# A change to a kernel

A Trainium2 kernel in raw Bass. Each change is traced through the code before it is run; then its result is given, and at the end why.

## The inputs

From the reference program:

~~~python
kernel_name = 'mk_cond_resid_d4_seqx_r4_b0f486'
~~~

The reference program's inputs, by name, type and shape:

~~~text
x: float32 [4, 512, 256]
cond_1024: float32 [4, 256]
L0_cond_w_q: float32 [256, 256]
L0_cond_b_q: float32 [256]
L0_cond_w_k: float32 [256, 256]
L0_cond_b_k: float32 [256]
L0_cond_w_v: float32 [256, 256]
L0_cond_b_v: float32 [256]
L0_cond_w_o: float32 [256, 256]
L0_cond_b_o: float32 [256]
L0_cond_w_f1: float32 [256, 1024]
L0_cond_b_f1: float32 [1024]
L0_cond_w_f2: float32 [1024, 256]
L0_cond_b_f2: float32 [256]
L0_cond_w_ada: float32 [256, 1536]
L0_cond_b_ada: float32 [1536]
L1_cond_W_z: float32 [256, 256]
L1_cond_U_z: float32 [256, 256]
L1_cond_C_z: float32 [256, 256]
L1_cond_b_z: float32 [256]
L1_cond_W_r: float32 [256, 256]
L1_cond_U_r: float32 [256, 256]
L1_cond_C_r: float32 [256, 256]
L1_cond_b_r: float32 [256]
L1_cond_W: float32 [256, 256]
L1_cond_U: float32 [256, 256]
L1_cond_C: float32 [256, 256]
L1_cond_b: float32 [256]
L2_cond_W_router: float32 [8, 512]
L2_cond_router_bias: float32 [8]
L2_cond_s_w1: float32 [2, 512, 256]
L2_cond_s_w3: float32 [2, 512, 256]
L2_cond_s_w2: float32 [2, 256, 512]
L2_cond_r_w1: float32 [8, 256, 256]
L2_cond_r_w2: float32 [8, 256, 256]
L3_cond_gate_w: float32 [768, 4]
L3_cond_gate_b: float32 [4]
L3_cond_time_w: float32 [256, 8]
L3_cond_time_b: float32 [8]
L3_cond_ew1: float32 [4, 256, 1024]
L3_cond_eb1: float32 [4, 1024]
L3_cond_ew2: float32 [4, 1024, 256]
L3_cond_eb2: float32 [4, 256]
L3_cond_sw1: float32 [256, 1024]
L3_cond_sb1: float32 [1024]
L3_cond_sw2: float32 [1024, 256]
L3_cond_sb2: float32 [256]
~~~

## The kernel

This version passes the check below. Parts that the changes do not touch are left out, as marked.

~~~python
import math
from contextlib import ExitStack
import concourse.bass as bass
from concourse import mybir
import numpy as np
ALU = mybir.AluOpType
ACT = mybir.ActivationFunctionType
AX = mybir.AxisListType
F32 = mybir.dt.float32
F32R = mybir.dt.float32r
BF16 = mybir.dt.bfloat16
F16 = mybir.dt.float16
I32 = mybir.dt.int32
P = 128
B, S, D = 4, 512, 256
NT = S // P
H = 16
HD = D // H
FF = 1024
EPS = 1e-7
EPS2 = EPS * EPS
MAX_TANH = float(np.float32(1.0 - 1e-5))
ATANH_MAX = float(np.arctanh(np.float64(np.float32(1.0 - 1e-5))))
# ... lines 24 to 33 stand in the diff
N_SHARED, N_ROUTED = 2, 8
HID_S, HID_R = 512, 256
PRODUCTS = ((0, 0), (0, 1), (1, 0))
WN = 2 * FF + FF // P * D
L2_SHAPES = ((N_SHARED, 2, HID_S), (N_SHARED, 2, HID_S), (N_SHARED, HID_S // P, D), (N_ROUTED, 2, HID_R), (N_ROUTED, HID_R // P, D))
L2_COLS = sum(e * k * n for e, k, n in L2_SHAPES)
def piece_of(w, at, n):
    return w[0][:, at:at + n] if at < WN else w[1][:, at - WN:at - WN + n]
def parts_of(w, n):
    at = sum(e * k * c for e, k, c in L2_SHAPES[:n])
    e, k, c = L2_SHAPES[n]
    return piece_of(w, at, e * k * c).rearrange("p (e k c) -> p e k c", e=e, k=k)
def vector_columns(dve, step, ready, done, at):
    count = {"step": 0, "ready": 0, "done": 0}
    def link(ins):
        count["step"] += 1
        ins.then_inc(step, 1)
        dve.wait_ge(step, at("step", count["step"]))
    def ask(ins):
        count["ready"] += 1
        ins.then_inc(ready, 1)
        dve.wait_ge(ready, at("ready", count["ready"]))
    def answered():
        count["done"] += 1
        dve.wait_ge(done, at("done", count["done"]))
    def newton(y, v, t):
        answered()
        link(dve.tensor_tensor(t, y, y, ALU.mult))
        link(dve.scalar_tensor_tensor(t, t, -0.5, v, ALU.mult, ALU.mult))
        link(dve.scalar_tensor_tensor(y, t, 1.5, y, ALU.add, ALU.mult))
    def clamp(ss, root, out, t):
        ask(dve.tensor_scalar(ss, ss, EPS2, None, ALU.max))
        newton(root, ss, t)
        link(dve.tensor_scalar(out, root, ATANH_MAX, 1.0, ALU.mult, ALU.min))
    return link, ask, answered, newton, clamp, count
def scalar_columns(act, step, ready, done, at):
    count = {"step": 0, "ready": 0}
    def arrive():
        count["ready"] += 1
        act.wait_ge(ready, at("ready", count["ready"]))
    def rsqrt(dst, src, tmp):
        arrive()
        count["step"] += 1
        act.activation(tmp, src, ACT.Ln).then_inc(step, 1)
        act.wait_ge(step, at("step", count["step"]))
        act.activation(dst, tmp, ACT.Exp, scale=-0.5).then_inc(done, 1)
    return arrive, rsqrt, count
def norm_columns(dve, columns, c, BS, MV):
    link, ask, answered, newton, _clamp, _count = columns
# ... lines 83 to 120 left out
def project_to_heads(nc, x, cond_t, w_qkv, b_qkv, w_ada, b_ada, ada, X, QKV, HF, C, ident):
    W = B * NT
    with ExitStack() as ctx:
        def sb(name, shape, dt=F32):
            return ctx.enter_context(nc.sbuf_tensor(name, shape, dt))
        def sem(name):
            return ctx.enter_context(nc.semaphore(name))
# ... lines 128 to 133 left out
        UT = sb("u_t", [P, NT, 2, P])
        SQ = sb("squares_qkv", [P, 2, 3 * D])
# ... lines 136 to 138 left out
        SSH = sb("head_ss", [P, W, 3 * H])
        HR = sb("head_rsqrt", [P, W, 3 * H])
        HT = sb("head_tmp", [P, W, 3 * H])
        LT = sb("log_tmp", [P, W, 3 * H])
        T3 = sb("qkv_cols", [P, 4, 3 * W])
        JKA = sb("junk_act", [P, D])
        PS = ctx.enter_context(nc.psum_tensor("ps_qkv", [P, 8, 512], F32))
        loads, cond_in = sem("loads"), sem("cond_in")
        cond_ready, ada_mm, ada_done = sem("cond_ready"), sem("ada_mm"), sem("ada_done")
        dve_step, act_step, cols_ready, cols_done = sem("dve_step"), sem("act_step"), sem("cols_ready"), sem("cols_done")
# ... lines 149 to 153 left out
        def c(n):
            return C[:, n, :]
        def at(kind, n):
            return n
        def parts(j):
            return ((0, 512, 2 + 2 * (j % 2)), (512, 768, 3 + 2 * (j % 2)))
        with nc.Block() as block:
# ... lines 161 to 201 left out
            def _(act):
                act.preload_act_table_set("natural_log_exp_and_others")
                arrive, rsqrt, count = scalar_columns(act, act_step, cols_ready, cols_done, at)
                norm_scalars(act, arrive, rsqrt, cols_done, c)
                act.sem_inc(raw_copied, 1)
                for i in range(B):
# ... lines 208 to 215 left out
                    for j in range(NT):
                        act.wait_ge(qkv_mm, i * NT + j + 1)
                        for a, z, bk in parts(j):
                            ins = act.activation(flat_qkv[:, bass.ds(i * NT + j, 1), a:z], PS[:, bk:bk + 1, 0:z - a], ACT.Copy)
# ... lines 220 to 229 left out
            def _(dve):
# ... lines 231 to 235 left out
                link, ask, answered, newton, clamp, count = columns
                for n in range(W):
                    ins = dve.bn_stats(BS[:, n, :], X[:, n, :])
# ... lines 239 to 250 left out
                for m in (1, 4):
                    dve.tensor_scalar(ada[:, :, m, :], ada[:, :, m, :], 1.0, None, ALU.add).then_inc(cond_ready, 1)
                dve.wait_ge(cond_ready, 3)
                for i in range(B):
                    for j in range(NT):
                        tile = bass.ds(i * NT + j, 1)
                        u = U[:, j:j + 1, :]
                        dve.scalar_tensor_tensor(u, X[:, tile, :], MV[:, 0, tile], ada[:, bass.ds(i, 1), 1, :],
                                                 ALU.subtract, ALU.mult).then_inc(centred, 1)
                    for j in range(NT):
                        tile = bass.ds(i * NT + j, 1)
                        u = U[:, j:j + 1, :]
                        dve.wait_ge(centred, i * NT + j + 1)
                        dve.scalar_tensor_tensor(u, u, C[:, 18, tile], ada[:, bass.ds(i, 1), 0, :],
# ... lines 265 to 267 left out
                clamp(c(7), c(8), c(19), c(16))
                def sum_squares(i, j):
                    dve.wait_ge(qkv_sq, i * NT + j + 1)
                    dve.tensor_reduce(SSH[:, bass.ds(i * NT + j, 1), :].rearrange("p a h -> p (a h)"),
                                      SQ[:, j % 2, :].rearrange("p (h d) -> p h d", d=HD), AX.X, ALU.add).then_inc(sq_summed, 1)
                for i in range(B):
                    for j in range(NT):
                        tile = bass.ds(i * NT + j, 1)
                        dve.wait_ge(raw_copied, i * NT + j + 2)
                        dve.scalar_tensor_tensor(flat_qkv[:, tile, :], flat_qkv[:, tile, :], C[:, 19, tile],
                                                 bias_qkv[:].unsqueeze(1), ALU.mult, ALU.add).then_inc(qkv_out, 1)
# ... lines 279 to 281 left out
                dve.wait_ge(sq_summed, W + 1)
                def by_head(t):
                    return t[:].rearrange("p n (t h) -> p (n t) h", h=H)
                link(dve.tensor_reduce(T3[:, 0, :], by_head(SSH), AX.X, ALU.add))
                ask(dve.tensor_scalar(T3[:, 0, :], T3[:, 0, :], EPS2, None, ALU.max))
                ask(dve.tensor_scalar(SSH[:], SSH[:], EPS2, None, ALU.max))
                newton(T3[:, 1, :], T3[:, 0, :], T3[:, 2, :])
                link(dve.tensor_scalar(T3[:, 1, :], T3[:, 1, :], ATANH_MAX, 1.0, ALU.mult, ALU.min))
                link(dve.tensor_scalar(T3[:, 1, :], T3[:, 1, :], TO_HEADS, None, ALU.mult))
# ... lines 291 to 297 stand in the diff
        def sem(name):
            return ctx.enter_context(nc.semaphore(name))
# ... lines 300 to 317 stand in the diff
        HT = sb("o_tmp", [P, NT, H])
# ... lines 319 to 588 stand in the diff
        def sb(name, shape, dt=F32):
            return ctx.enter_context(nc.sbuf_tensor(name, shape, dt))
        def sem(name):
            return ctx.enter_context(nc.semaphore(name))
        W1 = [sb(f"w_f1_{n}", [P, 2, FF], F32R) for n in ("high", "low")]
        W2 = [sb(f"w_f2_{n}", [P, FF // P, D], F32R) for n in ("high", "low")]
        bias_f1 = sb("bias_f1", [P, FF])
        bias_f2 = sb("bias_f2", [P, D])
        X1 = sb("x1", [P, W, D])
        X2 = sb("x2", [P, NT, D])
        U = XU
        US = sb("u_clamped", [P, NT, D])
        UT = [sb(f"u_ff_t_{n}", [P, NT, 2, P], F32R) for n in ("high", "low")]
# ... lines 602 to 606 left out
        BS = sb("bn_ff", [P, W, 6])
        MV = sb("mean_var_ff", [P, 2, W])
        JKA = sb("junk_act_ff", [P, FF])
        JKV = sb("junk_dve_ff", [P, NT, D])
        PS = ctx.enter_context(nc.psum_tensor("ps_ff", [P, 8, 512], F32))
        loads = sem("loads_ff")
        dve_step, act_step, cols_ready, cols_done = sem("dve_step_f"), sem("act_step_f"), sem("cols_ready_f"), sem("cols_done_f")
        gained, dotted, scaled, moved, counted = (
            sem("gained"), sem("dotted"), sem("scaled"), sem("moved"), sem("counted"))
# ... lines 616 to 622 left out
        def c(n):
            return C[:, n, :]
        def at(kind, n):
            return n
        def bank(n, a=0, z=512):
            return PS[:, n, a:z]
        with nc.Block() as block:
            @block.sync
            def _(sp):
                for dst, src in ((F1, w_f1), (F2, w_f2)):
                    sp.dma_start(dst, src.rearrange("(k p) n -> p k n", p=P)).then_inc(loads, 16)
                for dst, src in ((bias_f1, b_f1), (bias_f2, b_f2)):
# ... lines 635 to 637 left out
            def _(pe):
# ... lines 639 to 683 left out
            def _(act):
                act.preload_act_table_set("natural_log_exp_and_others")
                arrive, rsqrt, count = scalar_columns(act, act_step, cols_ready, cols_done, at)
                def squares(i, j, rows, column, before):
                    act.wait_ge(squared, i * NT + j + before + 1)
                    act.activation(JKA[:, 0:rows.shape[-1]], rows, ACT.Square,
                                   accum_out=C[:, column, bass.ds(i * NT + j, 1)]).then_inc(squared, 1)
# ... lines 691 to 748 left out
            def _(dve):
# ... lines 750 to 752 left out
                def mobius(r, A, src, gain, squared_before):
# ... lines 754 to 759 left out
                    else:
                        for i in range(B):
# ... lines 762 to 765 left out
                            for j in range(NT):
                                tile = bass.ds(i * NT + j, 1)
                                dve.wait_ge(gained, i * NT + j + 1)
                                dve.scalar_tensor_tensor(JKV[:, j:j + 1, :], src[:, tile, :], 1.0, A[:, tile, :], ALU.mult, ALU.mult,
                                                         accum_out=C[:, 16, tile]).then_inc(dotted, 1)
# ... lines 771 to 821 left out
                for i in range(B):
# ... lines 823 to 827 left out
                    def add_bias(j):
                        dve.wait_ge(h_mm, i * NT + j + 1)
                        for n in range(2):
                            dve.tensor_tensor(HB[:, j, n * 512:n * 512 + 512], bank(2 * (j % 2) + n),
                                              bias_f1[:, n * 512:n * 512 + 512], ALU.add).then_inc(h_out, 1)
                    def copy_out(j):
                        dve.wait_ge(ff_mm, i * NT + j + 1)
                        dve.tensor_copy(FO[:, bass.ds(i * NT + j, 1), :], PS[:, j:j + 1, 0:D]).then_inc(ff_copied, 1)
                    for j in range(NT - 1):
                        add_bias(j)
                    for j in range(NT):
                        dve.wait_ge(h_high, i * NT + j + 1)
                        dve.tensor_tensor(HTR[1][:, j % 2, :], PS[:, 4:6, :].rearrange("p a b -> p (a b)"),
                                          HTR[0][:, j % 2, :].bitcast(F32), ALU.subtract).then_inc(h_low, 1)
                        if j == 0:
                            add_bias(NT - 1)
# ... lines 844 to 846 left out
                    dve.wait_ge(squared, (i + 1) * NT + 2 * W + 1)
                clamp(c(7), c(8), c(19), c(16))
                dve.wait_ge(ff_copied, W + 1)
                for i in range(B):
                    for j in range(NT):
                        tile = bass.ds(i * NT + j, 1)
                        dve.scalar_tensor_tensor(FO[:, tile, :], FO[:, tile, :], C[:, 19, tile], bias_f2[:].unsqueeze(1),
# ... lines 854 to 856 left out
                for i in range(B):
                    def add_input(j):
                        dve.wait_ge(moved, i * NT + j + W + 1)
                        dve.tensor_tensor(X2[:, j:j + 1, :], X2[:, j:j + 1, :], X[:, bass.ds(i * NT + j, 1), :], ALU.add).then_inc(x_out, 1)
# ... lines 861 to 867 left out
            def _(pool):
                for n, (w, (high, low)) in enumerate(((F1, W1), (F2, W2))):
                    pool.wait_ge(w_high, n + 1)
                    pool.tensor_tensor(low[:], w, high[:].bitcast(F32), ALU.subtract).then_inc(w_low, 1)
def hyperbolic_block(nc, x, cond_t, w_qkv, b_qkv, w_o, b_o, w_f1, b_f1, w_f2, b_f2, w_ada, b_ada, XT, ident, ident_bf):
    with ExitStack() as held:
        def sb(name, shape):
            return held.enter_context(nc.sbuf_tensor(name, shape, F32))
        X = sb("x_tokens", [P, B * NT, D])
        ada = sb("ada", [P, B, 6, D])
        C = sb("cols", [P, 24, B * NT])
        squared = held.enter_context(nc.semaphore("squared"))
# ... lines 880 to 886 stand in the diff
    NEXT_BLOCKS = L2_COLS // NEXT
    with ExitStack() as ctx:
        def sb(name, shape, dt=F32):
            return ctx.enter_context(nc.sbuf_tensor(name, shape, dt))
        def sem(name):
            return ctx.enter_context(nc.semaphore(name))
        Wf = sb("w_x_sb", [P, 2, 3 * D])
        Wx = sb("w_x_parts", [P, 3, 2, 3 * D], BF16)
        XP = sb("x_parts", [P, 2, 3, 2, CH * B], BF16)
        XR = sb("x_rest", [P, 2, CH * B])
# ... lines 897 to 918 left out
        WN = sb("next_weights", [P, 2, NEXT // 2])
        PS = ctx.enter_context(nc.psum_tensor("gate_sums", [P, 2, 3, 512], F32))
# ... lines 921 to 934 left out
        N, BODY = 2 * CH, 8 * CH
# ... lines 936 to 940 left out
        with nc.Block() as block:
            @block.sync
            def _(sp):
# ... lines 944 to 956 left out
            def _(pe):
# ... lines 958 to 982 left out
                def share(out, g, value, last=False):
                    parts, part = value
# ... lines 985 to 1000 left out
                for s in range(S):
                    half, t = s // CH % 2, s % CH
# ... lines 1003 to 1062 left out
                def link(ins):
                    count[0] += 1
                    ins.then_inc(prep, 1)
                    dve.wait_ge(prep, count[0])
# ... lines 1067 to 1187 left out
        def sb(name, shape, dt=F32):
            return ctx.enter_context(nc.sbuf_tensor(name, shape, dt))
        def sem(name):
            return ctx.enter_context(nc.semaphore(name))
# ... lines 1192 to 1210 left out
        PS = ctx.enter_context(nc.psum_tensor("ps2", [P, 8, 512], F32))
        OUT, PAIR, GATE = 0, 2, 6
        r_in, x_high, x_split, h_full, h_high = sem("router_in"), sem("x_high_2"), sem("x_split_2"), sem("h_full"), sem("h_high")
        step, rows_ready, logit_mm, scored = sem("router_step"), sem("rows_ready"), sem("logit_mm"), sem("scored")
# ... lines 1215 to 1333 left out
                def link(ins):
                    count[0] += 1
                    ins.then_inc(step, 1)
                    dve.wait_ge(step, count[0])
# ... lines 1338 to 1438 left out
        def sb(name, shape, dt=F32):
            return ctx.enter_context(nc.sbuf_tensor(name, shape, dt))
        def sem(name):
            return ctx.enter_context(nc.semaphore(name))
# ... lines 1443 to 1460 left out
        AT = sb("g_places", [B, TOP_K, NE])
# ... lines 1462 to 1476 left out
        PS = ctx.enter_context(nc.psum_tensor("ps3", [P, 8, 512], F32))
        w_in = [sem("e_weights_0"), sem("e_weights_1")]
        b_in, g_in = sem("e_biases"), sem("g_in")
        step, routed, route_mm, route_act = sem("g_step"), sem("routed"), sem("route_mm"), sem("route_act")
# ... lines 1481 to 1484 left out
        first_mm, activated, h_ready, second_mm, weighted, summed, stored = (
            sem("first_mm3"), sem("activated_s"), sem("hidden_ready3"), sem("second_mm3"), sem("weighted"),
            sem("summed"), sem("stored"))
# ... lines 1488 to 1504 left out
        def tokens(f, b):
            return XT[:, f, 0:XT_COLS].rearrange("p (t b) -> p b t", b=B)[:, b, :]
# ... lines 1507 to 1625 left out
                def link(ins):
                    count[0] += 1
                    ins.then_inc(step, 1)
                    dve.wait_ge(step, count[0])
# ... lines 1630 to 1744 left out
        ident = ctx.enter_context(nc.sbuf_tensor("ident", [P, P], F32))
        ident_bf = ctx.enter_context(nc.sbuf_tensor("ident_bf", [P, P], BF16))
# ... lines 1747 to 1779 left out
        both = np.concatenate([own(prefix + routed), own(prefix + shared)[None]])
# ... lines 1781 to 1807 left out
~~~

## The check

Each version is built for the chip and then run in the instruction-level simulator with its race detector on. The run must end, and the outputs must be finite and agree with the reference within bounds. A version can fail by a data race, a semaphore race, a deadlock, NaN or inf, wrong values, a read of memory that it has not written, or a refusal by the build. The simulator fills memory that was never written with NaN and refuses most reads of bytes that still belong to an earlier tile.

## Change 1, to the kernel above

~~~diff
--- before.py
+++ after.py
@@ -24,10 +24,6 @@
 def beta(a, b):
     return math.exp(math.lgamma(a) + math.lgamma(b) - math.lgamma(a + b))
 TO_HEADS = beta(HD / 2, 0.5) / beta(D / 2, 0.5)
-SLOTS = 8
-Q_SLOTS = ((0, 0, 1, 2), (0, 4, 1, 1), (1, 2, 1, 2), (1, 6, 1, 1), (2, 5, 2, 2))
-K_SLOTS = ((0, 0, 2, 2), (0, 5, 1, 1), (1, 1, 2, 2), (1, 7, 1, 1), (2, 4, 2, 2))
-L0_DVE_STEPS = 18
 CH = 16
 XT_COLS = B * S
 TOP_K = 2
@@ -291,7 +287,8 @@
                 newton(HR[:], SSH[:], HT[:])
                 link(dve.scalar_tensor_tensor(by_head(HF), by_head(HR), ATANH_MAX,
                                               T3[:, 1, :].unsqueeze(2).broadcast_to([P, 3 * W, H]), ALU.mult, ALU.min))
-def attend(nc, w_o, b_o, ada, X, QKV, HF, C, XU, ident, ident_bf, squared):
+def attend(nc, w_o, b_o, ada, X, QKV, HF, C, XU, ident, squared):
+    G = B * 16
     with ExitStack() as ctx:
         def sb(name, shape, dt=F32):
             return ctx.enter_context(nc.sbuf_tensor(name, shape, dt))
@@ -300,18 +297,13 @@
         Wo = sb("w_o_sb", [P, 2, D])
         bias_o = sb("bias_o", [P, D])
         UT = sb("attn_t", [P, NT, 2, P])
-        QS, R1 = (sb(name, [P, 2 * H, HD])[:] for name in ("qk_scaled", "qk_rest"))
-        JKA = sb("junk_attn", [P, D])
-        JKV = sb("junk_dve_attn", [P, 2, D])
-        PT = [sb(f"qk_parts_{n}", [P, 3, 2 * H, HD], BF16) for n in range(2)]
-        ST = sb("qk_stack", [P, 2 * H, SLOTS, HD], BF16)
-        QKT = sb("qk_t", [P, 2 * H, S], BF16)
-        VP = sb("v_ones", [P, NT, H, 32])
+        JKV = sb("junk_dve_attn", [P, 3, D])
+        mask = sb("head_mask", [P, 2])
+        QT = sb("q_t", [P, 2, 2, S])
+        KT = sb("k_t", [P, 2, 2, 2, S])
+        VP = sb("v_ones", [P, 2, NT, H, 32])
         PR = sb("probs", [P, 4, 2, S])
         OT = sb("o_t", [P, 4, S])
-        SQ = PR[:, 1, :, :].rearrange("p c t -> p (c t)").rearrange("p (j d) -> p j d", j=NT)
-        OV = PR[:, 0, :, :].rearrange("p c t -> p (c t)").rearrange("p (j h d) -> p j h d", j=NT, h=H)
-        AT = sb("tangent", [P, NT, D])
         SSH = sb("o_ss", [P, NT, H])
         HR = sb("o_rsqrt", [P, NT, H])
         OF = sb("o_factor", [P, NT, H])
@@ -319,270 +311,327 @@
         LT = sb("o_log", [P, NT, H])
         RS = sb("row_recip", [P, NT, H])
         PS = ctx.enter_context(nc.psum_tensor("ps_attn", [P, 8, 512], F32))
-        loads, v_cleared = sem("loads_o"), sem("v_cleared")
-        cut_step = sem("cut_step")
+        loads, v_cleared, mask_ready = sem("loads_o"), sem("v_cleared"), sem("mask_ready")
         dve_step, act_step, cols_ready, cols_done = sem("dve_step_a"), sem("act_step_a"), sem("cols_ready_a"), sem("cols_done_a")
-        stacked, stack_turned = sem("stacked"), sem("stack_turned")
-        stack_copied_v, stack_copied_a = sem("stack_copied_v"), sem("stack_copied_a")
+        qk_scaled, qk_turned, q_copied, k_copied, v_scaled = (
+            sem("qk_scaled"), sem("qk_turned"), sem("q_copied"), sem("k_copied"), sem("v_scaled"))
         scores_mm, probs_ready, pv_mm = sem("scores_mm"), sem("probs_ready"), sem("pv_mm")
         o_copied, o_turned, o_out, o_sq = sem("o_copied"), sem("o_turned"), sem("o_out"), sem("o_sq")
         attn_in, attn_turned, attn_copied = sem("attn_in"), sem("attn_turned"), sem("attn_copied")
         attn_mm, attn_out, gained, dotted = sem("attn_mm"), sem("attn_out"), sem("gained_a"), sem("dotted_a")
         def bank(n, a=0, z=512):
             return PS[:, n, a:z]
-        def bank_bf(n):
-            return PS[:, n, :].bitcast(BF16)
-        def flat(ap):
-            return ap.rearrange("p a b -> p (a b)")
-        STEPS = {"step": L0_DVE_STEPS, "ready": 2, "done": 2}
+        def dead(i, n):
+            return QKV[:, i * NT:(i + 1) * NT, :, :].rearrange("p n h d -> p (n h d)")[:, n * NT * D:(n + 1) * NT * D]
+        def OV(i, j):
+            return dead(i, 0).rearrange("p (j h d) -> p j h d", j=NT, h=H)[:, j, :, :]
+        def SQ(i, j):
+            return dead(i, 1)[:, j * D:j * D + D]
+        def AT(i, j):
+            return dead(i, 2)[:, j * D:j * D + D]
+        def q_bank(i, j):
+            return j if i == 0 else 7
+        def k_bank(i, j):
+            return 4 + j if i == 0 else 7
+        def narrow_bank(i, j):
+            return (4 + j, 0) if i == B - 1 else (7, j % 2 * D)
+        def pair(i, j):
+            return i * NT + (j + 1 if i == B - 1 else j // 2 * 2 + 2)
+        def o_bank(i, j):
+            return j if i == B - 1 else 7
+        def head(hg, r):
+            return hg // 2 * 8 + 2 * r + hg % 2
         with nc.Block() as block:
             @block.sync
             def _(sp):
-                sp.dma_start(Wo[:], w_o.rearrange("(k p) n -> p k n", p=P)).then_inc(loads, 16)
+                rows = w_o.rearrange("(c r e d) n -> r e d c n", c=2, r=4, e=2)
+                for r in range(4):
+                    for e in range(2):
+                        sp.dma_start(Wo[e * 64 + r * HD:e * 64 + r * HD + HD, :, :], rows[r, e]).then_inc(loads, 16)
                 sp.dma_start(bias_o[:], b_o.rearrange("(a n) -> a n", a=1).broadcast_to([P, D])).then_inc(loads, 16)
             @block.tensor
             def _(pe):
-                pe.wait_ge(loads, 32)
-                def turn_stack(i, j):
-                    pe.wait_ge(stacked, i * NT * 10 + (j + 1) * 10)
-                    for g in range(4):
-                        n = j * 4 + g
-                        if n >= 2:
-                            pe.wait_ge((stack_copied_v, stack_copied_a)[n % 2], i * 8 + (n - 2) // 2 + 1)
-                        for h in range(8):
-                            mm = pe.transpose(bank_bf(6 + n % 2)[:, h * P:h * P + P],
-                                              flat(ST[:, g * 8 + h, :, :]), ident_bf[:])
-                        mm.then_inc(stack_turned, 1)
-                def attention(i):
-                    pe.wait_ge(stack_copied_v, i * 8 + 8)
-                    pe.wait_ge(stack_copied_a, i * 8 + 8)
-                    def scores(m):
-                        n, e = m // 2, m % 2
-                        hg, kt = n // 4, n % 4
-                        if m >= 3:
-                            pe.wait_ge(probs_ready, i * 32 + m - 2)
-                        for c in range(2):
-                            h = hg * 4 + e * 2 + c
-                            mm = pe.matmul(bank(2 * (m % 3) + c), QKT[:, H + h, kt * P:kt * P + P], QKT[:, h, :],
-                                           start=True, stop=True)
-                        mm.then_inc(scores_mm, 1)
-                    def weighted(n):
-                        hg, kt = n // 4, n % 4
-                        pe.wait_ge(probs_ready, i * 32 + 2 * n + 2)
-                        if kt == 0 and hg >= 2:
-                            pe.wait_ge(o_copied, i * 4 + hg - 1)
-                        for q in range(4):
-                            mm = pe.matmul(PS[32 * q:32 * q + 32, 6 + hg % 2, :], VP[:, kt, hg * 4 + q, :],
-                                           PR[:, (2 * n + q // 2) % 4, q % 2, :], start=(kt == 0), stop=(kt == 3),
-                                           skip_group_check=True)
-                        mm.then_inc(pv_mm, 1)
-                    for m in range(3):
-                        scores(m)
-                    for n in range(16):
-                        weighted(n)
-                        if 2 * n + 3 < 32:
-                            scores(2 * n + 3)
-                        if 2 * n + 4 < 32:
-                            scores(2 * n + 4)
-                def finish(i, following):
+                pe.wait_ge(loads, 144)
+                def turn_qk(i, j):
+                    pe.wait_ge(qk_scaled, i * NT + j + 1)
+                    if i and j:
+                        pe.wait_ge(q_copied, i * NT + j)
+                        pe.wait_ge(k_copied, i * NT + j)
+                    elif i > 1:
+                        pe.wait_ge(o_out, (i - 1) * NT)
+                    src = QKV[:, i * NT + j, :, :].rearrange("p h d -> p (h d)")
+                    for a in range(4):
+                        n = q_bank(i, j) if a < 2 else k_bank(i, j)
+                        mm = pe.transpose(bank(n, a * P, a * P + P), src[:, a * P:a * P + P], ident[:])
+                    mm.then_inc(qk_turned, 1)
+                def scores(g, half):
+                    i, hg, kt, m = g // 16, g // 4 % 4, g % 4, 2 * g + half
+                    if g % 16 == 0 and half == 0:
+                        pe.wait_ge(q_copied, (i + 1) * NT)
+                        pe.wait_ge(k_copied, (i + 1) * NT)
+                    if m >= 3:
+                        pe.wait_ge(probs_ready, m - 2)
+                    for r in (2 * half, 2 * half + 1):
+                        rows = slice(32 * r, 32 * r + 32)
+                        mm = pe.matmul(bank(2 * (m % 3) + r % 2), KT[rows, i % 2, hg % 2, hg // 2, kt * P:kt * P + P],
+                                       QT[rows, i % 2, hg // 2, :], start=True, stop=True)
+                    mm.then_inc(scores_mm, 1)
+                def weighted(g):
+                    i, hg, kt = g // 16, g // 4 % 4, g % 4
+                    pe.wait_ge(probs_ready, 2 * g + 2)
+                    if g % 16 == 0:
+                        pe.wait_ge(v_scaled, (i + 1) * NT)
+                    if kt == 0 and g:
+                        pe.wait_ge(o_copied, g // 4)
+                    for r in range(4):
+                        mm = pe.matmul(PS[32 * r:32 * r + 32, 6, :], VP[:, i % 2, kt, head(hg, r), :],
+                                       PR[:, (2 * g + r // 2) % 4, r % 2, :], start=(kt == 0), stop=(kt == 3),
+                                       skip_group_check=True)
+                    mm.then_inc(pv_mm, 1)
+                def turn_o(i, j):
                     pe.wait_ge(o_copied, i * 4 + 4)
-                    for j in range(NT):
+                    if i < B - 1:
+                        if j:
+                            pe.wait_ge(o_out, i * NT + j)
+                        elif i:
+                            pe.wait_ge(attn_out, i * NT)
+                    for hg in range(4):
+                        mm = pe.transpose(bank(o_bank(i, j), hg * P, hg * P + P), OT[:, hg, j * P:j * P + P], ident[:])
+                    mm.then_inc(o_turned, 1)
+                def turn_tangent(i, j):
+                    pe.wait_ge(attn_in, i * NT + j + 1)
+                    if i < B - 1:
                         if j >= 2:
-                            pe.wait_ge(o_out, i * NT + j - 1)
-                        for g in range(4):
-                            mm = pe.transpose(bank(j % 2, g * P, g * P + P), OT[:, g, j * P:j * P + P], ident[:])
-                        mm.then_inc(o_turned, 1)
-                    if following is not None:
-                        for j in range(3):
-                            turn_stack(following, j)
-                    for j in range(NT):
-                        pe.wait_ge(attn_in, i * NT + j + 1)
-                        if j >= 2:
-                            pe.wait_ge(attn_copied, i * NT + j - 1)
-                        for k in range(2):
-                            mm = pe.transpose(bank(2 + j % 2, k * P, k * P + P), AT[:, j, k * P:k * P + P], ident[:])
-                        mm.then_inc(attn_turned, 1)
-                    for j in range(NT):
-                        pe.wait_ge(attn_copied, i * NT + j + 1)
-                        if j >= 2:
-                            pe.wait_ge(attn_out, i * NT + j - 1)
-                        for k in range(2):
-                            mm = pe.matmul(bank(4 + j % 2, 0, D), UT[:, j, k, :], Wo[:, k, :], start=(k == 0), stop=(k == 1))
-                        mm.then_inc(attn_mm, 1)
-                    if following is not None:
-                        turn_stack(following, 3)
+                            pe.wait_ge(attn_copied, i * NT + 2)
+                        elif i < B - 2:
+                            pe.wait_ge(q_copied, (i + 3) * NT)
+                            pe.wait_ge(k_copied, (i + 3) * NT)
+                        else:
+                            pe.wait_ge(o_out, (i + 1) * NT)
+                    n, a = narrow_bank(i, j)
+                    for k in range(2):
+                        mm = pe.transpose(bank(n, a + k * P, a + k * P + P), AT(i, j)[:, k * P:k * P + P], ident[:])
+                    mm.then_inc(attn_turned, 1)
+                def out_product(i, j):
+                    pe.wait_ge(attn_copied, i * NT + (j + 1 if i == B - 1 else NT))
+                    if i < B - 1 and j >= 2:
+                        pe.wait_ge(attn_out, i * NT + 2)
+                    n, a = (j, 0) if i == B - 1 else narrow_bank(i, j)
+                    for k in range(2):
+                        mm = pe.matmul(bank(n, a, a + D), UT[:, j, k, :], Wo[:, k, :], start=(k == 0), stop=(k == 1),
+                                       skip_group_check=True)
+                    mm.then_inc(attn_mm, 1)
+                def between(g):
+                    i, n = g // 16, g % 16
+                    if i and n < 4:
+                        turn_o(i - 1, n)
+                    if i + 1 < B and 4 <= n < 8:
+                        turn_qk(i + 1, n - 4)
+                    if i and n in (10, 11):
+                        for j in (2 * n - 20, 2 * n - 19):
+                            turn_tangent(i - 1, j)
+                    if i and n in (12, 13):
+                        for j in (2 * n - 24, 2 * n - 23):
+                            out_product(i - 1, j)
                 for j in range(NT):
-                    turn_stack(0, j)
-                for i in range(B - 1):
-                    attention(i)
-                    finish(i, i + 1)
-                attention(B - 1)
-                finish(B - 1, None)
+                    turn_qk(0, j)
+                for half in range(2):
+                    scores(0, half)
+                for g in range(G):
+                    if g + 1 < G:
+                        for half in range(2):
+                            scores(g + 1, half)
+                    between(g)
+                    weighted(g)
+                for j in range(NT):
+                    turn_o(B - 1, j)
+                for j in range(NT):
+                    turn_tangent(B - 1, j)
+                for j in range(NT):
+                    out_product(B - 1, j)
             def c(n):
                 return C[:, n, 0:NT]
+            def at(kind, n):
+                return n
             @block.scalar
             def _(act):
                 act.preload_act_table_set("natural_log_exp_and_others")
                 act.sem_inc(squared, 1)
-                def copy_stack(i, j):
-                    for n in (4 * j + 1, 4 * j + 3):
-                        act.wait_ge(stack_turned, i * 16 + n + 1)
-                        g = n % 4
-                        act.activation(QKT[:, g * 8:g * 8 + 8, j * P:j * P + P],
-                                       bank_bf(7).rearrange("p (h t) -> p h t", t=P), ACT.Copy).then_inc(stack_copied_a, 1)
-                def attention(i):
-                    for m in range(32):
-                        act.wait_ge(scores_mm, i * 32 + m + 1)
-                        if m >= 4:
-                            act.wait_ge(pv_mm, i * 16 + m // 2 - 1)
+                arrive, rsqrt, count = scalar_columns(act, act_step, cols_ready, cols_done, at)
+                def square_o(i, j):
+                    act.wait_ge(o_out, i * NT + j + 1)
+                    act.activation(SQ(i, j), OV(i, j).rearrange("p h d -> p (h d)"), ACT.Square).then_inc(o_sq, 1)
+                for j in range(NT):
+                    act.wait_ge(qk_turned, j + 1)
+                    act.activation(QT[:, 0, :, j * P:j * P + P], bank(j, 0, D).rearrange("p (c t) -> p c t", c=2), ACT.Copy
+                                   ).then_inc(q_copied, 1)
+                for g in range(G):
+                    i, n = g // 16, g % 16
+                    for m in (2 * g, 2 * g + 1):
+                        act.wait_ge(scores_mm, m + 1)
+                        if g >= 2:
+                            act.wait_ge(pv_mm, g - 1)
                         act.activation(PR[:, m % 4, :, :], PS[:, 2 * (m % 3):2 * (m % 3) + 2, :], ACT.Exp,
                                        scale=1.0 / math.sqrt(HD)).then_inc(probs_ready, 1)
-                def finish(i, following):
-                    arrive, rsqrt, count = scalar_columns(act, act_step, cols_ready, cols_done, lambda kind, n: i * 2 + n)
-                    for j in range(NT):
-                        act.wait_ge(o_out, i * NT + j + 1)
-                        act.activation(SQ[:, j, :], flat(OV[:, j, :, :]), ACT.Square).then_inc(o_sq, 1)
-                    if following is not None:
-                        copy_stack(following, 0)
-                    rsqrt(HR[:], SSH[:], LT[:])
-                    if following is not None:
-                        copy_stack(following, 1)
-                    rsqrt(c(1), c(0), c(20))
-                    if following is not None:
-                        copy_stack(following, 2)
-                    for j in range(NT):
-                        act.wait_ge(attn_turned, i * NT + j + 1)
-                        act.activation(flat(UT[:, j, :, :]), bank(2 + j % 2, 0, D), ACT.Copy).then_inc(attn_copied, 1)
-                    for j in range(NT):
-                        act.wait_ge(attn_out, i * NT + j + 1)
-                        act.wait_ge(squared, i * NT + j + 1)
-                        act.activation(JKA[:].unsqueeze(1), XU[:, bass.ds(i * NT + j, 1), :], ACT.Square,
-                                       accum_out=C[:, 9, bass.ds(i * NT + j, 1)]).then_inc(squared, 1)
-                    if following is not None:
-                        copy_stack(following, 3)
+                    if i and 1 <= n < 5:
+                        square_o(i - 1, n - 1)
+                    if i and n == 6:
+                        rsqrt(HR[:], SSH[:], LT[:])
+                    if i and n == 8:
+                        rsqrt(c(1), c(0), c(20))
                 for j in range(NT):
-                    copy_stack(0, j)
-                for i in range(B - 1):
-                    attention(i)
-                    finish(i, i + 1)
-                attention(B - 1)
-                finish(B - 1, None)
+                    square_o(B - 1, j)
+                rsqrt(HR[:], SSH[:], LT[:])
+                rsqrt(c(1), c(0), c(20))
+                for j in range(NT):
+                    act.wait_ge(attn_turned, (B - 1) * NT + j + 1)
+                    n, a = narrow_bank(B - 1, j)
+                    act.activation(UT[:, j, :, :].rearrange("p k t -> p (k t)"), bank(n, a, a + D), ACT.Copy).then_inc(attn_copied, 1)
             @block.vector
             def _(dve):
-                dve.memset(VP[:], 0.0).then_inc(v_cleared, 1)
-                dve.wait_ge(v_cleared, 1)
-                dve.memset(VP[:, :, :, HD:HD + 1], 1.0).then_inc(v_cleared, 1)
-                dve.wait_ge(v_cleared, 2)
-                dve.wait_ge(loads, 32)
-                def tokens(i, j, a, z):
-                    return QKV[:, bass.ds(i * NT + j, 1), a:z, :].rearrange("p a h d -> p (a h) d")
-                def heads(i, j, a, z):
-                    return HF[:, bass.ds(i * NT + j, 1), a:z].rearrange("p a h -> p (a h)").unsqueeze(2).broadcast_to([P, z - a, HD])
-                def copy_stack(i, j):
-                    for n in (4 * j, 4 * j + 2):
-                        dve.wait_ge(stack_turned, i * 16 + n + 1)
-                        g = n % 4
-                        dve.tensor_copy(QKT[:, g * 8:g * 8 + 8, j * P:j * P + P],
-                                        bank_bf(6).rearrange("p (h t) -> p h t", t=P)).then_inc(stack_copied_v, 1)
-                def cut_parts(i, j):
-                    def cut(n, ins):
-                        ins.then_inc(cut_step, 1)
-                        dve.wait_ge(cut_step, i * NT * 5 + j * 5 + n + 1)
-                    p1, p2, p3 = (PT[j % 2][:, n, :, :] for n in range(3))
-                    cut(0, dve.tensor_tensor(QS, tokens(i, j, 0, 2 * H), heads(i, j, 0, 2 * H), ALU.mult))
-                    cut(1, dve.tensor_copy(p1, QS))
-                    cut(2, dve.tensor_tensor(R1, QS, p1, ALU.subtract))
-                    cut(3, dve.tensor_copy(p2, R1))
-                    cut(4, dve.tensor_tensor(p3, R1, p2, ALU.subtract))
-                def fill_stack(i, j, first=False):
-                    if not first:
-                        dve.wait_ge(stack_turned, i * 16 + j * 4)
-                    for half, copies in ((0, Q_SLOTS), (1, K_SLOTS)):
-                        hs = slice(half * H, half * H + H)
-                        for part, first, slot_step, n in copies:
-                            dst = ST[:, hs, first:first + slot_step * (n - 1) + 1:slot_step, :]
-                            src = PT[j % 2][:, part, hs, :].unsqueeze(2).broadcast_to([P, H, n, HD])
-                            dve.tensor_copy(dst, src).then_inc(stacked, 1)
+                link, ask, answered, newton, clamp, count = vector_columns(dve, dve_step, cols_ready, cols_done, at)
+                def scale_qk(i, j):
+                    qk = QKV[:, i * NT + j, 0:2 * H, :]
+                    dve.tensor_tensor(qk, qk, HF[:, i * NT + j, 0:2 * H].unsqueeze(2).broadcast_to([P, 2 * H, HD]),
+                                      ALU.mult).then_inc(qk_scaled, 1)
                 def scale_v(i, j):
-                    dve.tensor_tensor(VP[:, j, :, 0:HD], tokens(i, j, 2 * H, 3 * H), heads(i, j, 2 * H, 3 * H), ALU.mult)
-                def attention(i, following):
-                    if following is not None:
-                        cut_parts(following, 0)
-                        fill_stack(following, 0)
-                        cut_parts(following, 1)
-                        cut_parts(following, 2)
-                    for g in range(4):
-                        dve.wait_ge(pv_mm, i * 16 + 4 * g + 4)
-                        dve.tensor_copy(OT[:, g, :], bank(6 + g % 2)).then_inc(o_copied, 1)
-                def finish(i, following):
-                    link, ask, answered, newton, clamp, count = vector_columns(
-                        dve, dve_step, cols_ready, cols_done, lambda kind, n: i * STEPS[kind] + n)
-                    def sum_o(j):
-                        dve.wait_ge(o_sq, i * NT + j + 1)
-                        return dve.tensor_reduce(SSH[:, j, :], SQ[:, j, :].rearrange("p (h d) -> p h d", d=HD), AX.X, ALU.add)
-                    for j in range(NT):
-                        dve.wait_ge(o_turned, i * NT + j + 1)
-                        o = bank(j % 2).rearrange("p (h d) -> p h d", d=32)
-                        link(dve.reciprocal(RS[:, j, :].unsqueeze(2), o[:, :, HD:HD + 1]))
-                        dve.tensor_tensor(OV[:, j, :, :], o[:, :, 0:HD], RS[:, j, :].unsqueeze(2).broadcast_to([P, H, HD]),
-                                          ALU.mult).then_inc(o_out, 1)
-                        if j:
-                            sum_o(j - 1)
-                    link(sum_o(NT - 1))
+                    dve.tensor_tensor(VP[:, i % 2, j, :, 0:HD], QKV[:, i * NT + j, 2 * H:3 * H, :],
+                                      HF[:, i * NT + j, 2 * H:3 * H].unsqueeze(2).broadcast_to([P, H, HD]), ALU.mult).then_inc(v_scaled, 1)
+                def copy_k(i, j):
+                    dve.wait_ge(qk_turned, i * NT + j + 1)
+                    n = k_bank(i, j)
+                    for e in range(2):
+                        ins = dve.tensor_scalar(KT[:, i % 2, e, :, j * P:j * P + P], bank(n, D, 2 * D).rearrange("p (c t) -> p c t", c=2),
+                                                mask[:, e:e + 1], None, ALU.mult)
+                    ins.then_inc(k_copied, 1)
+                def copy_q(i, j):
+                    dve.tensor_copy(QT[:, i % 2, :, j * P:j * P + P], bank(7, 0, D).rearrange("p (c t) -> p c t", c=2)).then_inc(q_copied, 1)
+                def copy_o(n):
+                    dve.wait_ge(pv_mm, 4 * n + 4)
+                    dve.tensor_copy(OT[:, n % 4, :], bank(6)).then_inc(o_copied, 1)
+                def divide_o(i, j):
+                    dve.wait_ge(o_turned, i * NT + j + 1)
+                    o = bank(o_bank(i, j)).rearrange("p (h d) -> p h d", d=32)
+                    link(dve.reciprocal(RS[:, j, :].unsqueeze(2), o[:, :, HD:HD + 1]))
+                    dve.tensor_tensor(OV(i, j), o[:, :, 0:HD], RS[:, j, :].unsqueeze(2).broadcast_to([P, H, HD]),
+                                      ALU.mult).then_inc(o_out, 1)
+                def sum_o(i, j):
+                    dve.wait_ge(o_sq, i * NT + j + 1)
+                    return dve.tensor_reduce(SSH[:, j, :], SQ(i, j).rearrange("p (h d) -> p h d", d=HD), AX.X, ALU.add)
+                def ask_heads(i):
+                    link(sum_o(i, NT - 1))
                     ask(dve.tensor_scalar(SSH[:], SSH[:], EPS2, None, ALU.max))
-                    if following is not None:
-                        for j in range(NT):
-                            scale_v(following, j)
-                        copy_stack(following, 0)
-                        fill_stack(following, 1)
-                        cut_parts(following, 3)
+                def ask_rows():
                     newton(HR[:], SSH[:], HT[:])
                     link(dve.tensor_scalar(OF[:], HR[:], ATANH_MAX, 1.0, ALU.mult, ALU.min))
                     link(dve.tensor_tensor(HT[:], OF[:], OF[:], ALU.mult))
                     link(dve.tensor_tensor(HT[:], HT[:], SSH[:], ALU.mult))
                     link(dve.tensor_reduce(c(0), HT[:], AX.X, ALU.add))
                     ask(dve.tensor_scalar(c(0), c(0), 1.0 / TO_HEADS ** 2, EPS2, ALU.mult, ALU.max))
-                    if following is not None:
-                        copy_stack(following, 1)
-                        fill_stack(following, 2)
+                def tangents(i):
                     newton(c(1), c(0), c(16))
                     link(dve.tensor_scalar(c(2), c(1), ATANH_MAX, 1.0, ALU.mult, ALU.min))
                     link(dve.tensor_scalar(c(2), c(2), 1.0 / TO_HEADS, None, ALU.mult))
                     link(dve.tensor_tensor(OF[:], OF[:], c(2).unsqueeze(2).broadcast_to([P, NT, H]), ALU.mult))
                     for j in range(NT):
-                        dve.tensor_tensor(AT[:, j, :].rearrange("p (h d) -> p h d", d=HD), OV[:, j, :, :],
+                        dve.tensor_tensor(AT(i, j).rearrange("p (h d) -> p h d", d=HD), OV(i, j),
                                           OF[:, j, :].unsqueeze(2).broadcast_to([P, H, HD]), ALU.mult).then_inc(attn_in, 1)
-                    if following is not None:
-                        copy_stack(following, 2)
-                        fill_stack(following, 3)
-                    for j in range(NT):
-                        dve.wait_ge(attn_mm, i * NT + j + 1)
-                        dve.tensor_tensor(XU[:, bass.ds(i * NT + j, 1), :], PS[:, 4 + j % 2:5 + j % 2, 0:D],
-                                          bias_o[:].unsqueeze(1), ALU.add).then_inc(attn_out, 1)
-                    if following is not None:
-                        copy_stack(following, 3)
-                    for j in range(NT):
-                        tile = bass.ds(i * NT + j, 1)
-                        dve.wait_ge(squared, i * NT + j + 2)
-                        dve.tensor_tensor(XU[:, tile, :], XU[:, tile, :], ada[:, bass.ds(i, 1), 2, :], ALU.mult).then_inc(gained, 1)
-                    for j in range(NT):
-                        tile = bass.ds(i * NT + j, 1)
-                        dve.wait_ge(gained, i * NT + j + 1)
-                        for n, (other, column) in enumerate(((X, 23), (XU, 11))):
-                            dve.scalar_tensor_tensor(JKV[:, n:n + 1, :], other[:, tile, :], 1.0, XU[:, tile, :], ALU.mult, ALU.mult,
-                                                     accum_out=C[:, column, tile]).then_inc(dotted, 1)
-                        dve.wait_ge(dotted, (i * NT + j + 1) * 2)
-                    assert count == STEPS, count
+                def copy_tangent(i, j):
+                    dve.wait_ge(attn_turned, pair(i, j))
+                    n, a = narrow_bank(i, j)
+                    dve.tensor_copy(UT[:, j, :, :].rearrange("p k t -> p (k t)"), bank(n, a, a + D)).then_inc(attn_copied, 1)
+                def add_bias(i, j):
+                    dve.wait_ge(attn_mm, pair(i, j))
+                    n, a = (j, 0) if i == B - 1 else narrow_bank(i, j)
+                    dve.tensor_tensor(XU[:, i * NT + j, :], bank(n, a, a + D), bias_o[:], ALU.add).then_inc(attn_out, 1)
+                def square_rows(i, j):
+                    tile = i * NT + j
+                    dve.wait_ge(attn_out, tile + 1)
+                    dve.wait_ge(squared, tile + 1)
+                    dve.scalar_tensor_tensor(JKV[:, 2, :], XU[:, tile, :], 1.0, XU[:, tile, :], ALU.mult, ALU.mult,
+                                             accum_out=C[:, 9, tile:tile + 1]).then_inc(squared, 1)
+                def gain(i, j):
+                    tile = i * NT + j
+                    dve.wait_ge(squared, tile + 2)
+                    dve.tensor_tensor(XU[:, tile, :], XU[:, tile, :], ada[:, i, 2, :], ALU.mult).then_inc(gained, 1)
+                def dots(i, j):
+                    tile = i * NT + j
+                    dve.wait_ge(gained, tile + 1)
+                    if tile:
+                        dve.wait_ge(dotted, 2 * tile)
+                    for n, (other, column) in enumerate(((X, 23), (XU, 11))):
+                        dve.scalar_tensor_tensor(JKV[:, n, :], other[:, tile, :], 1.0, XU[:, tile, :], ALU.mult, ALU.mult,
+                                                 accum_out=C[:, column, tile:tile + 1]).then_inc(dotted, 1)
+                dve.memset(VP[:], 0.0).then_inc(v_cleared, 1)
+                dve.tensor_reduce(mask[:, 0:1], ident[:].rearrange("p (g e d) -> p e g d", e=2, d=HD)[:, 0, :, :], AX.XY, ALU.add
+                                  ).then_inc(mask_ready, 1)
+                dve.wait_ge(v_cleared, 1)
+                for half in range(2):
+                    ins = dve.memset(VP[:, half, :, :, HD:HD + 1], 1.0)
+                ins.then_inc(v_cleared, 1)
+                dve.wait_ge(mask_ready, 1)
+                dve.tensor_scalar(mask[:, 1:2], mask[:, 0:1], -1.0, 1.0, ALU.mult, ALU.add).then_inc(mask_ready, 1)
+                dve.wait_ge(v_cleared, 2)
+                dve.wait_ge(mask_ready, 2)
+                dve.wait_ge(loads, 144)
                 for j in range(NT):
-                    cut_parts(0, j)
+                    scale_qk(0, j)
+                    if j:
+                        copy_k(0, j - 1)
+                copy_k(0, NT - 1)
+                for j in range(NT):
                     scale_v(0, j)
-                    fill_stack(0, j, first=(j == 0))
-                    copy_stack(0, j)
-                for i in range(B - 1):
-                    attention(i, i + 1)
-                    finish(i, i + 1)
-                attention(B - 1, None)
-                finish(B - 1, None)
+                for g in range(G):
+                    i, n = g // 16, g % 16
+                    if g and n % 4 == 0:
+                        copy_o(g // 4 - 1)
+                    if i and n < 4:
+                        divide_o(i - 1, n)
+                    if i + 1 < B and n < 4:
+                        scale_qk(i + 1, n)
+                    if i and 2 <= n < 5:
+                        sum_o(i - 1, n - 2)
+                    if i and n == 5:
+                        ask_heads(i - 1)
+                    if i + 1 < B and 4 <= n < 8:
+                        copy_k(i + 1, n - 4)
+                        copy_q(i + 1, n - 4)
+                        scale_v(i + 1, n - 4)
+                    if i and n == 7:
+                        ask_rows()
+                    if i and n == 9:
+                        tangents(i - 1)
+                    if i and n in (10, 11):
+                        for j in (2 * n - 20, 2 * n - 19):
+                            copy_tangent(i - 1, j)
+                    if i and n in (12, 13):
+                        for j in (2 * n - 24, 2 * n - 23):
+                            add_bias(i - 1, j)
+                        for j in (2 * n - 24, 2 * n - 23):
+                            square_rows(i - 1, j)
+                    if i and n == 14:
+                        for j in range(NT):
+                            gain(i - 1, j)
+                        dots(i - 1, 0)
+                    if i and n == 15:
+                        for j in range(1, NT):
+                            dots(i - 1, j)
+                i = B - 1
+                copy_o(G // 4 - 1)
+                for j in range(NT):
+                    divide_o(i, j)
+                    if j:
+                        sum_o(i, j - 1)
+                ask_heads(i)
+                ask_rows()
+                tangents(i)
+                for j in range(NT):
+                    add_bias(i, j)
+                    square_rows(i, j)
+                for j in range(NT):
+                    gain(i, j)
+                for j in range(NT):
+                    dots(i, j)
 def feed_forward(nc, w_f1, b_f1, w_f2, b_f2, ada, X, C, XU, XT, ident, squared):
     W = B * NT
     with ExitStack() as ctx:
@@ -880,7 +929,7 @@
         XU = XT[:].rearrange("p k n -> p (k n)")[:, 0:B * NT * D].rearrange("p (n d) -> p n d", d=D)
         with nc.sbuf_tensor("qkv", [P, B * NT, 3 * H, HD], F32) as QKV, nc.sbuf_tensor("head_factor", [P, B * NT, 3 * H], F32) as HF:
             project_to_heads(nc, x, cond_t, w_qkv, b_qkv, w_ada, b_ada, ada, X, QKV, HF, C, ident)
-            attend(nc, w_o, b_o, ada, X, QKV, HF, C, XU, ident, ident_bf, squared)
+            attend(nc, w_o, b_o, ada, X, QKV, HF, C, XU, ident, squared)
         feed_forward(nc, w_f1, b_f1, w_f2, b_f2, ada, X, C, XU, XT, ident, squared)
 def gru(nc, w_x, u_h, c_v, b_v, cond_t, XT, ident_bf, w_next, next_parts, ident):
     NEXT = 1024
~~~

### Trace

1. Hunks in order.
 - Constants: `SLOTS`, `Q_SLOTS`, `K_SLOTS` and `L0_DVE_STEPS` go.
 - `attend` signature: `ident_bf` goes and `G = 64` comes.
 - Buffers: the bf16 parts, stack, `QKT`, `AT` and `JKA` go. `mask`, `QT` and `KT` come. `VP` gets two halves and `JKV` three rows. `OV`, `SQ` and `AT` become views of finished `QKV` blocks.
 - Semaphores: new `qk_scaled`, `qk_turned`, `q_copied`, `k_copied`, `v_scaled`, `mask_ready`.
 - DMA: `Wo` comes in eight row-permuted pieces.
 - PE: a software pipeline over g = 0..63. Scores use banks 0-5, weighted sums bank 6, everything else bank 7.
 - ACT and DVE: the same pipeline; the sums of squares of `XU` move to DVE.
 - The call site drops `ident_bf`.

2. Space. New tiles per partition, in KiB: Wo 2, bias 1, UT 4, JKV 3, QT 8, KT 16, VP 16, PR 16, OT 8, about 74. The removed layout had QKT 32, ST 8, PT 6, QS and R1 4, VP 8, AT 4, and with the shared tiles came to about 96. The footprint shrinks.

3. Head order: do the permutations agree? A q channel is c·128 + r·32 + e·16 + d. `turn_qk` puts chunk c at partition r·32 + e·16 + d. Scores take rows 32r of chunk `hg // 2`, with `KT` masked by e = `hg % 2`, which selects head 8c + 2r + e, the value of `head(hg, r)`. `mask[:, 0:1]` sums identity columns with e = 0, so it is 1 where (p//16) is even; column 1 is its complement. `turn_o` gives position hg·4 + r, so within chunk c the row is e·64 + r·16 + d. The DMA writes `Wo[e * 64 + r * HD...]` from `"(c r e d) n -> r e d c n"`. These match. Head norms are summed over all heads, so order does not affect them.

4. `loads`: 8 + 1 DMAs at 16 each give 144, and both PE and DVE wait for 144, the full total; partial counts cannot satisfy it.

5. Prologue. `turn_qk(0, j)` writes q to bank j columns 0-255 and k to bank 4+j columns 256-511. ACT reads bank j, DVE reads bank 4+j, PE moves on to other banks, so no bank is shared. Scores m = 0 waits `q_copied` 4 and `k_copied` 4 before reusing banks 0 and 1. ACT supplies the first four `q_copied`; DVE's fifth needs `qk_turned` 5, which PE issues only after that wait. No mixed count can satisfy it.

6. Score banks. For m = 3, banks 0 and 1 are reused after `probs_ready` 1, the exp of m = 0. In general `m - 2` covers exp m-3. Rows r and r+1 go to different banks, which respects the Trainium skill's PSUM warning about different row tiles in one bank. `PR[m % 4]`: ACT at g waits `pv_mm` g-1, so weighted(g-2), reader of m-4, is finished.

7. Bank 6: weighted writes four 32-partition quadrants, each with its own start at kt = 0. The next group waits `o_copied` g//4, and `copy_o` waits `pv_mm` 4n+4. This closes both directions.

8. Bank 7, its users in turn. Block 0, n = 4..7: `turn_qk(1, j)`; j > 0 waits both copies of j-1. g = 15 issues scores(16), which waits `q_copied` 8 and `k_copied` 8, before `turn_o(0, 0)` at g = 16. Then `turn_o(0, j)` waits `o_out` j. `turn_qk(2, 0)` at n = 4 waits `o_out` 4. `turn_tangent(0, 0)` at n = 10 waits `q_copied` 12 and `k_copied` 12, which DVE reaches at n = 7. j = 2 waits `attn_copied` 2, covering both halves; `copy_tangent` waits `pair`, so DVE never reads while PE writes the other half. `out_product` waits `attn_copied` 4, and its j = 2 waits `attn_out` 2. `turn_o(1, 0)` waits `attn_out` 4. For i = 2 tangents wait `o_out` 12, as no later q exists. The cycle is closed.

9. Does a second `start` in bank 7 spoil the first sum? j = 0 has both k products done before j = 1 clears the bits, and the skill says bits are cleared, not data. No damage.

10. Finished `QKV` as scratch. `OV(i)` is written in block i+1 over columns that PE transposed (DVE waited `qk_turned` in `copy_k`) and that `scale_v(i)` read; `v_scaled` reached weighted, whose `pv_mm` DVE waited for. `SQ` by ACT follows `o_out`. `AT` by DVE follows `o_sq` through `link(sum_o)` and `cols_done`. The three 1024-column parts of 3072 are disjoint.

11. Double buffers. `QT`/`KT` half (i+1)%2 is written at n = 4 of block i after `qk_turned`; PE completes matmuls in program order, so block i-1's scores are past. `VP` half: block i-1's weighted sums were waited for by `copy_o`. `OT[:, 0]` is rewritten at n = 4, after `divide_o(i-1, 3)` waited all four `o_turned`. `UT` in block i is rewritten after `attn_turned`, which follows the older products.

12. Is there a wait cycle? Run g = 16..20. DVE: `copy_o(3)` needs `pv_mm` 16, already issued at g = 15. PE `turn_o(0, 0)` needs `o_copied` 4: supplied. DVE divides, giving `o_out` 1; ACT at n = 1 runs its exps first, then `square_o`. DVE at n = 2 waits `o_sq` 1, given at ACT n = 1. `ask_heads` n = 5, rsqrt n = 6, `ask_rows` n = 7, rsqrt n = 8, `tangents` n = 9, PE n = 10. Every waited event comes earlier in its producer's stream, with exps always ahead of the helper work. No cycle appears.

13. Same-engine DVE reads: `reciprocal` is linked, `SSH` passes through the linked last `sum_o` (one FIFO queue), `XU` through `attn_out` then `squared` then `gained`. `JKV[:, 2]` rewrite waits `squared` tile+1; rows 0 and 1 wait `dotted` 2·tile. `squared` begins with ACT's 1, DVE adds 16 only after seeing it, and the total of 17 is the old total.

14. Last block. `turn_o(3, j)` uses bank j after weighted(63) waited all exps. `turn_tangent(3, j)` uses 4+j; bank 7's last reader, `add_bias(2, 3)`, precedes `attn_in` 13 on DVE. `out_product(3, j)` waits ACT's `attn_copied`; bank j was divided before. ACT reads 4+j, DVE reads j. The switch of `attn_copied` from DVE to ACT happens after PE waited 12.

15. Operands: each DVE tensor op has at most one PSUM input; outputs are fp32; tile starts 0/32/64/96 agree on both matmul operands. Whether the left-out lines use the removed constants is not shown.

16. Nothing failing was found. The riskiest access is shared bank 7, where tangent transposes follow q/k transposes; `pe.wait_ge(q_copied, (i + 3) * NT)` with its `k_copied` twin closes it. The forecast is a pass.

Verdict before the run: it passes the check (chance of passing: 88 in 100).

### Result

The version passed the check. It also gave the right result on a Trainium2 chip.

## Why change 1 passed

A near version failed with a data race:

~~~text
PsumBankConflict: PSUM bank conflict (core 0): Activation READ(ps_attn) and the earlier DVE READ(ps_attn) both use PSUM bank 0, partitions 0-31, and nothing orders them: the earlier instruction is DVE instruction #160 and engine Activation is only synchronized with DVE instructions through #157.
[cut]
~~~

From that version to this one (the hunks that bear on the fault; 3 others are left out):

~~~diff
--- before.py
+++ after.py
@@ -330,8 +330,12 @@
         def AT(i, j):
             return dead(i, 2)[:, j * D:j * D + D]
-        def turned_bank(i, j):
-            return (j, 0) if i == 0 else (7, 0)
+        def q_bank(i, j):
+            return j if i == 0 else 7
+        def k_bank(i, j):
+            return 4 + j if i == 0 else 7
         def narrow_bank(i, j):
-            return (4 + j // 2, j % 2 * D) if i == B - 1 else (7, j % 2 * D)
+            return (4 + j, 0) if i == B - 1 else (7, j % 2 * D)
+        def pair(i, j):
+            return i * NT + (j + 1 if i == B - 1 else j // 2 * 2 + 2)
         def o_bank(i, j):
             return j if i == B - 1 else 7
@@ -356,7 +360,7 @@
                     elif i > 1:
                         pe.wait_ge(o_out, (i - 1) * NT)
-                    n, _ = turned_bank(i, j)
                     src = QKV[:, i * NT + j, :, :].rearrange("p h d -> p (h d)")
                     for a in range(4):
+                        n = q_bank(i, j) if a < 2 else k_bank(i, j)
                         mm = pe.transpose(bank(n, a * P, a * P + P), src[:, a * P:a * P + P], ident[:])
                     mm.then_inc(qk_turned, 1)
@@ -496,5 +500,5 @@
                 def copy_k(i, j):
                     dve.wait_ge(qk_turned, i * NT + j + 1)
-                    n, _ = turned_bank(i, j)
+                    n = k_bank(i, j)
                     for e in range(2):
                         ins = dve.tensor_scalar(KT[:, i % 2, e, :, j * P:j * P + P], bank(n, D, 2 * D).rearrange("p (c t) -> p c t", c=2),
~~~

The easiest place to break is the first block's prologue. ACT copies q out with `bank(j, 0, D)` and DVE copies k out with `bank(n, D, 2 * D)`. Both are released by the same `qk_turned` increment, and nothing orders one copy against the other.

In the near version `turned_bank` gave `(j, 0)` for `i == 0`, so q and k of one tile lay in one bank, in disjoint columns. Its message reports Activation and DVE both reading bank 0, partitions 0-31. The pair is not named in full; the likely one is the `j = 0` q copy and `copy_k(0, 0)`. ACT being synchronized only through #157 fits an order that comes from `qk_scaled` by way of PE, ahead of the k copy.

The deciding rule is in the message and in the Trainium skill's PSUM page: two engines on one bank and quadrant collide, reads against reads and disjoint columns included.

Here `return 4 + j if i == 0 else 7` puts k in banks 4-7 while q stays in 0-3. In later blocks both share bank 7, but `copy_k` and `copy_q` both run on DVE.

The same comparison adds `pair`, the count that `copy_tangent` and `add_bias` wait for in this version, and changes the last block's banks in `narrow_bank`; together with PE's waits at j = 2 for `attn_copied` 2 and `attn_out` 2 (step 8), these keep PE from writing half of a bank while a copy reads the other half. What those older lines would have done alone is not run.

The trace in hindsight. The forecast was right. Step 5 decided it: q in bank j, k in bank 4+j, two readers in different banks. That is the line the near version lacked, though step 16 ranked later bank 7 traffic as riskier. Steps 8 and 14 close the pair waits and the last block's banks.

Step 1 is false in "everything else bank 7": the first block's transposes use banks 0-3 and 4-7, and the last block's closing work uses banks j and 4+j, as steps 5 and 14 say.

The recounted sums (74 and about 96 KiB, 144 for `loads`, 17 for `squared`) hold. The pass, with the right result on a chip, settles the open point of step 15, removed constants in left-out lines, as far as the build goes.

To carry over. When two engines evacuate parts of one transposed tile after the same semaphore, check that their parts lie in different PSUM banks or quadrants, or that a wait orders the reads; disjoint columns and read-only access do not help.
